# A change to a kernel

A Trainium2 kernel in raw Bass. Each change is traced through the code before it is run; then its result is given, and at the end why.

## The inputs

From the reference program:

~~~python
kernel_name = 'mk_decoder_postln_d2_seqx_r4_bc47c2'
~~~

The reference program's inputs, by name, type and shape:

~~~text
x: float32 [8, 100, 256]
ctx_1024: float32 [8, 361, 256]
mask_Bx1xSxS2_ik1: int32 [8, 1, 100, 361]
L0_attn_Wa_w: float32 [64, 256]
L0_attn_Wa_b: float32 [64]
L0_attn_B_w: float32 [64, 256]
L0_attn_C_w: float32 [256, 64]
L0_attn_D_w: float32 [256, 256]
L0_xattn_Wq: float32 [256, 256]
L0_xattn_bq: float32 [256]
L0_xattn_Wk: float32 [256, 256]
L0_xattn_bk: float32 [256]
L0_xattn_Wv: float32 [256, 256]
L0_xattn_bv: float32 [256]
L0_xattn_Wo: float32 [256, 256]
L0_xattn_bo: float32 [256]
L0_ffn_gate_w: float32 [8, 256]
L0_ffn_expert_w: float32 [8, 256, 256]
L0_ffn_expert_b: float32 [8, 256]
L0_ffn_combine_w: float32 [256, 256]
L1_attn_norm_w: float32 [4, 256]
L1_attn_W_in: float32 [4, 1024, 256]
L1_attn_conv_w: float32 [4, 512, 4]
L1_attn_conv_b: float32 [4, 512]
L1_attn_W_x: float32 [4, 96, 512]
L1_attn_W_dt: float32 [4, 512, 64]
L1_attn_b_dt: float32 [4, 512]
L1_attn_A_log: float32 [4, 512, 16]
L1_attn_D: float32 [4, 512]
L1_attn_W_out: float32 [4, 256, 512]
L1_xattn_Wq: float32 [256, 256]
L1_xattn_bq: float32 [256]
L1_xattn_Wk: float32 [256, 256]
L1_xattn_bk: float32 [256]
L1_xattn_Wv: float32 [256, 256]
L1_xattn_bv: float32 [256]
L1_xattn_Wo: float32 [256, 256]
L1_xattn_bo: float32 [256]
L1_ffn_clip_x: float32 [1]
L1_ffn_clip_down: float32 [1]
L1_ffn_w_gate: float32 [704, 256]
L1_ffn_w_up: float32 [704, 256]
L1_ffn_w_down: float32 [256, 704]
~~~

## The kernel

This version passes the check below. Parts that the changes do not touch are left out, as marked.

~~~python
from contextlib import ExitStack
import concourse.bass as bass
from concourse import mybir
ALU = mybir.AluOpType
ACT = mybir.ActivationFunctionType
F32 = mybir.dt.float32
BF16 = mybir.dt.bfloat16
I32 = mybir.dt.int32
AX = mybir.AxisListType
RMAX = bass.bass_isa.ReduceOp.max
B, S, D = 8, 100, 256
SK = 361
T = B * S
P = 128
KD = D // P
NST = 64
H, DK = 16, 16
# ... lines 18 to 23 left out
RK, NS, DC = 64, 16, 4
# ... lines 25 to 27 left out
I = 704
IC = 8
IP = I // IC
QMAX = 127.0
# ... lines 32 to 34 left out
ROUND = 12582912.0
# ... lines 36 to 41 left out
QUAD = 4
# ... lines 43 to 51 left out
AT = {
    "K": (0, 1),
    "K1": (6, 7),
    "V0": (2, 3, 4),
    "V": ((8, 18, 19), (10, 13, 14)),
    "Q": 9,
# ... lines 58 to 142 left out
def wait(eng, sem, value):
    if isinstance(value, int) and value <= 0:
        return
    eng.wait_ge(sem, value)
class Steps:
    def __init__(self, eng, sem):
        self.eng, self.sem, self.n = eng, sem, 0
    def mark(self, ins):
        ins.then_inc(self.sem, 1)
        self.n += 1
    def settle(self):
        self.eng.wait_ge(self.sem, self.n)
# ... lines 155 to 184 left out
        self.zt = region.take(2, D)
        self.x2 = region.take(2, D)
    def take_queries(self, region):
        self.x1 = region.take(2, D)
# ... lines 189 to 192 left out
def decoder(nc, inp, out):
    ctx = ExitStack()
    with ctx:
        def sem(name):
            return ctx.enter_context(nc.semaphore(name))
# ... lines 198 to 201 left out
        x_tok = sb("x_tok", [S, B, D])
# ... lines 203 to 212 left out
        stat = sb("stat", [P, 4, 24])
# ... lines 214 to 281 left out
        wg_f, wu_f = ffn.take(IC, D), ffn.take(IC, D)
        wd_f = ffn.take(KD, I)
        wg_q, wu_q = ffn.take(IC, D, dtype=BF16), ffn.take(IC, D, dtype=BF16)
        wd_q = ffn.take(KD, I, dtype=BF16)
# ... lines 286 to 292 left out
        hh = ffn.take(IC, T)
        hq = ffn.take(IC, T, dtype=BF16)
# ... lines 295 to 301 left out
        ld_attn, ld_moe, ld_ffn = (sem(n) for n in ("ld_attn", "ld_moe", "ld_ffn"))
# ... lines 303 to 306 left out
        n_stat, n_step, n_root = sem("n_stat"), sem("n_step"), sem("n_root")
        ab_full, dec_ready, h_ready, y_full, z1_ready, xt_full, xt_ready, xo_ready = (sem(n) for n in (
            "ab_full", "dec_ready", "h_ready", "y_full", "z1_ready", "xt_full", "xt_ready", "xo_ready"))
        z1_out = sem("z1_out")
        hstat = sb("hstat", [P, 2, 5, QUAD])
        anyv = sb("anyv", [P, 4])
        astep, vstep = Steps(nc.scalar, act_steps), Steps(nc.vector, dve_steps)
        N_CONST = 17
# ... lines 315 to 320 stand in the diff
            return (k + 1,) if r == 0 and 0 <= k + 1 < B else ()
        def fin(g, at):
            k, r = divmod(g - at, H)
            return (k - 1,) if r == 0 and 0 <= k - 1 < B else ()
        def keys_at(g, layer):
            for c in range(KD):
                for b in pre(g, AT["K"][c]):
# ... lines 328 to 331 left out
        def values_at(g, layer):
            for kc in range(KC):
                for b in pre(g, AT["V0"][kc]):
                    if b == 0:
                        yield b, kc
                for b in pre(g, AT["V"][layer][kc]):
                    if b > 0:
                        yield b, kc
        def has_head(v):
            return 0 <= v < B * H
        def has_quad(n):
            return 0 <= n < B * QUADS
        class Attn:
            def __init__(self, layer, rows):
                self.layer = layer
                self.steps = STEPS if layer == 0 else STEPS[H:]
# ... lines 348 to 373 left out
                self.x_ready, self.y_ready = sem(n + "x_ready"), sem(n + "y_ready")
                self.lg_ready = sem(n + "lg_ready")
                self.in_ready = sem(n + "in_ready")
# ... lines 377 to 379 left out
                self.out_ready = sem(n + "out_ready")
# ... lines 381 to 435 left out
            def wait_free(self, eng, b, name):
# ... lines 437 to 442 left out
                wait(eng, self.prod_free[k % 3], k // 3)
# ... lines 444 to 455 left out
        def load_attn(sp, layer):
            for dst, name in ((wq, "Wq"), (wk, "Wk"), (wv, "Wv"), (bq, "bq"), (bk, "bk")):
                sp.dma_start(dst[:], inp[f"L{layer}_{name}"]).then_inc(ld_attn, 16)
# ... lines 459 to 479 left out
        def step(ins):
            vstep.mark(ins)
            vstep.settle()
# ... lines 483 to 485 left out
        norms = Norms()
        def norm_start(par, z, whole=True, table=stat):
            V = nc.vector
            st = table[0:S, par]
            step(V.bn_stats(st[:, 0:6], z))
            V.memset(held[0:1, 0:1], 0.0)
            ins = V.bn_aggr(st[:, 6:8], st[:, 0:6])
            if whole:
                ins.then_inc(n_stat, 1)
                norms.begun += 1
            else:
                vstep.mark(ins)
        def norm_root(pool, par, many=1, table=stat):
            G_ = nc.gpsimd
            st = table[0:S, par:par + many]
            var, v, y, t = (st[:, :, k:k + 1] for k in (7, 8, 9, 10))
            n = norms.rooted = norms.rooted + 1
            def mark(ins, k):
                ins.then_inc(n_step, 1)
                pool.wait_ge(n_step, 5 * (n - 1) + k)
            pool.wait_ge(n_stat, n)
            mark(G_.tensor_scalar(v, var, LN_EPS, 1.0, ALU.add, ALU.mult), 1)
            mark(G_.tensor_tensor(y, v, cst[0:S, 3:4].rearrange("p (o a) -> p o a", o=1).to_broadcast([S, many, 1]),
                                  ALU.pow), 2)
            mark(G_.tensor_tensor(t, y, y, ALU.mult), 3)
            mark(G_.tensor_tensor(t, t, v, ALU.mult), 4)
            mark(G_.tensor_scalar(t, t, -0.5, 1.5, ALU.mult, ALU.add), 5)
            G_.tensor_tensor(y, y, t, ALU.mult).then_inc(n_root, 1)
        def norm_end(dve, par, z, dst, done, again=False):
            norms.ended += not again
# ... lines 516 to 521 stand in the diff
        a_bias = sem("a_bias")
        def table(act, which):
            act.add_instruction(mybir.InstLoadActFuncSet(
                name=nc.get_next_instruction_name(), act_func_set_id=which, engine=mybir.EngineType.Activation))
        def mm(outp, lhsT, rhs, first, last):
            return nc.tensor.matmul(outp, lhsT, rhs, start=first, stop=last)
        def pe_k(pe, a, b, par, c):
            if c == 0:
                half = 8 * (a.layer + 1)
                pe.wait_ge(a.ctx_in[par], half * b + half * (2 - par))
# ... lines 532 to 537 left out
        def pe_v(pe, a, b, par, kc):
            n = f"V{kc}"
# ... lines 540 to 558 left out
        def pe_scores(pe, a, n):
# ... lines 560 to 571 left out
            wait(pe, a.exp_ready, n * QUAD)
# ... lines 573 to 590 left out
        def pe_values(pe, a, n):
# ... lines 592 to 594 left out
            if qd == 0:
                a.wait_read(pe, b, "V2")
                wait(pe, a.cT_ready, b)
# ... lines 598 to 620 left out
        def pe_turn(pe, a, b, name, src):
            a.wait_free(pe, b, name)
            for k in range(KD):
                last = nc.tensor.transpose(ps[:, a.bank(b, name), k * S:(k + 1) * S], src[:, k * P:(k + 1) * P],
                                           ident[0:S, 0:S])
            last.then_inc(a.made(b, name), 1)
# ... lines 627 to 647 left out
        def pe_attn(pe, a, steps):
            for g in steps:
# ... lines 650 to 663 left out
                if a.layer == 0:
# ... lines 665 to 676 left out
                    for b in fin(g, AT["SM"]):
                        pe_sums(pe, a, b)
                    for b in fin(g, AT["O"]):
                        pe_o(pe, a, b, b % 2)
                    for b in fin(g, AT["XT"]):
                        pe.wait_ge(a.x_ready, b + 1)
                        pe_turn(pe, a, b, "XT", a.x2[0:S, b % 2])
                    for b in fin(g, AT["LG"]):
                        pe_logits(pe, a, b, b % 2)
                    for j in range(E // 2):
                        for b in fin(g, AT["E"][j]):
                            pe_experts(pe, a, b, b % 2, j)
                    for b in fin(g, AT["MT"]):
                        pe.wait_ge(a.so_free, 4 * (b + 1))
                        pe_turn(pe, a, b, "MT", mx[0:S, b % 2])
                    for b in fin(g, AT["CM"]):
                        pe_combine(pe, a, b, b % 2)
                else:
                    for b in pre(g, AT["1XT"]):
                        pe.wait_ge(a.in_ready, b + 1)
                        pe_turn(pe, a, b, "XT", a.x1[0:S, b % 2])
                    for b in pre(g, AT["1Q"]):
                        a.wait_read(pe, b, "XT")
                        pe_q(pe, a, b, b % 2)
                    for b in fin(g, AT["1O"]):
                        pe_o(pe, a, b, b % 2)
                    if g == H * B + 6:
# ... lines 704 to 710 stand in the diff
            for k in range(KD):
                mm(ps[0:S, YBANK[b], 0:D], xT0[:, k, b * S:(b + 1) * S], dw_[:, k, :], k == 0, False)
        def pe_xt(pe, b):
            pe.wait_ge(z1_out, b + 1)
            if b >= 2:
                pe.wait_ge(xt_ready, b - 1)
            elif b == 0:
                pe.wait_ge(h_ready, G)
                pe.wait_ge(consts, N_CONST)
            for k in range(KD):
                last = nc.tensor.transpose(ps[:, 2 + b % 2, k * S:(k + 1) * S], x_tok[:, b, k * P:(k + 1) * P],
                                           ident[0:S, 0:S])
            last.then_inc(xt_full, 1)
        def act_k(act, a, b, par, c):
            n = f"K{c}"
            a.wait_full(act, b, n)
            if c == 0:
                wait(act, a.s_full, (b - 1) * QUADS)
            nc.scalar.activation(a.kT[:, par, c], ps[:, a.bank(b, n), 0:SK], ACT.Identity,
                                 bias=bk[:, c:c + 1], scale=1.0).then_inc(a.freed(b, n), 1)
        def act_exp(act, a, v):
            n, i = divmod(v, QUAD)
            act.wait_ge(a.max_ready, 2 * n + i // 2 + 1)
            nc.scalar.activation(a.es[0:S, v % 8, 0:SK], ps[0:S, i, 0:SK], ACT.Exp,
                                 bias=hstat[0:S, n % 2, 0, i:i + 1], scale=1.0,
                                 accum_out=hstat[0:S, n % 2, 1, i:i + 1]).then_inc(a.exp_ready, 1)
        def act_probs(act, a, n, r):
# ... lines 738 to 740 left out
            wait(act, a.av_full, n - 1)
            nc.scalar.activation(a.aT[:, n % 2, r * QUAD * S:(r + 1) * QUAD * S], ps[:, a.bank(b, name), 0:QUAD * S],
                                 ACT.Copy).then_inc(a.freed(b, name), 1)
        def act_turn(act, a, b, name, dst, scale=1.0):
            a.wait_full(act, b, name)
            nc.scalar.activation(dst, ps[:, a.bank(b, name), 0:KD * S], ACT.Copy, scale=scale).then_inc(a.freed(b, name), 1)
        def act_attn(act, a, steps):
            for g in steps:
# ... lines 749 to 759 left out
                if a.layer == 0:
# ... lines 761 to 789 left out
                    for b in fin(g, AT["LG"]):
                        st = stat[0:S, b % 2]
                        act.wait_ge(a.lg_ready, b + 1)
                        nc.scalar.activation(probs[0:S, b % 2], ps[0:S, a.bank(b, "LG"), 0:E], ACT.Exp,
                                             bias=st[:, 12:13], scale=1.0,
                                             accum_out=st[:, 13:14]).then_inc(a.freed(b, "LG"), 1)
                    for j in range(E // 2):
                        for b in fin(g, AT["E"][j]):
                            a.wait_full(act, b, f"E{j}")
                            wait(act, a.so_free, b * 4 + j - 1)
                            nc.scalar.activation(so[0:S, j % 2], ps[0:S, a.bank(b, f"E{j}"), :], ACT.Tanh,
                                                 scale=0.5).then_inc(a.th_ready, 1)
# ... lines 802 to 805 left out
                else:
# ... lines 807 to 813 left out
                    for b in fin(g, AT["1FTc"]):
                        a.wait_full(act, b, "FT")
                        nc.scalar.activation(xT5[:, :, b * S:(b + 1) * S],
                                             ps[:, a.bank(b, "FT"), 0:KD * S].rearrange("p (k t) -> p k t", k=KD),
                                             ACT.Copy).then_inc(a.freed(b, "FT"), 1)
# ... lines 819 to 830 left out
        def gp_residual(pool, a, b):
            pool.wait_ge(a.in_ready, b + 1)
            nc.gpsimd.tensor_tensor(x_tok[:, b, :], a.x1[0:S, b % 2], bob[:, :], ALU.add).then_inc(xo2, 1)
        def pool_attn(pool, a):
            for g in a.steps:
                n, i = divmod(g, QUAD)
# ... lines 837 to 840 left out
                if a.layer == 0:
                    for b in pre(g, AT["xo"]):
                        pool.wait_ge(xt_full, b + 1)
                        nc.gpsimd.tensor_tensor(x_tok[:, b, :], x_tok[:, b, :], bob[:, :], ALU.add).then_inc(xo_ready, 1)
                    for at in ("N1", "N2"):
                        for b in fin(g, AT[at]):
# ... lines 847 to 850 left out
                    if g == AHEAD["gD"]:
                        pool.wait_ge(a.x_ready, B)
                        for c in range(CD):
                            gm_delta(pool, 0, 0, c)
                    if g == AHEAD["gB"][0]:
                        pool.wait_ge(gates_ready, B)
                        gm_bx(pool, 0)
                    if g == AHEAD["gB"][1]:
                        pool.wait_ge(a.so_free, 4 * B)
                        gm_bx(pool, 1)
# ... lines 861 to 870 stand in the diff
                G_.tensor_scalar(exp3[:, k], exb, 1.0, 1.0, ALU.mult, ALU.mult).then_inc(a_bias, 1)
                pool.wait_ge(a_bias, n)
            def left(k, n):
                G_.tensor_tensor(exb, exb, exp3[:, k], ALU.subtract).then_inc(a_bias, 1)
                pool.wait_ge(a_bias, n)
            pool.wait_ge(ld_exb, 16)
# ... lines 877 to 881 left out
            G_.memset(ones3[0:3, :], 1.0).then_inc(a_bias, 1)
# ... lines 883 to 891 left out
        def dve_v(dve, a, b, par, kc):
            n = f"V{kc}"
            r = rows(kc)
            a.wait_full(dve, b, n)
            if kc == 0:
                wait(dve, a.av_full, (b - 1) * QUADS)
# ... lines 898 to 902 left out
            nc.vector.tensor_tensor(v, ps[0:r, a.bank(b, n), 0:D].rearrange("p (h d) -> p h d", h=per),
                                    bvb[0:r, :].rearrange("p (h d) -> p h d", h=per), ALU.add).then_inc(a.freed(b, n), 1)
# ... lines 905 to 913 left out
        def dve_scale(dve, a, n, i, k):
            dve.wait_ge(a.exp_ready, n * QUAD + i + k)
            st = hstat[0:S, n % 2]
# ... lines 917 to 946 left out
        def dve_gates(dve, a, b, par):
            st = stat[0:S, par]
# ... lines 949 to 956 left out
            step(nc.vector.tensor_tensor(cmp2[0:S], cmp2[0:S], ltri[0:S], ALU.mult))
            step(nc.vector.tensor_tensor(cmp1[0:S], cmp1[0:S], cmp2[0:S], ALU.add))
            step(nc.vector.tensor_reduce(st[:, 16:24], cmp1[0:S], AX.X, ALU.add))
            nc.vector.scalar_tensor_tensor(pr, st[:, 16:24], float(TOP), pr, ALU.is_lt, ALU.mult).then_inc(gates_ready, 1)
            dve.wait_ge(gates_ready, b + 1)
        def dve_mix(dve, a, b, par, j):
            m, pr = mx[0:S, par], probs[0:S, par]
            dve.wait_ge(a.th_ready, b * 4 + j + 1)
            nc.vector.scalar_tensor_tensor(so[0:S, j % 2], so[0:S, j % 2], 1.0, ps[0:S, a.bank(b, f"E{j}"), :],
                                           ALU.add, ALU.mult).then_inc(a.freed(b, f"E{j}"), 1)
            a.wait_read(dve, b, f"E{j}")
            for e in (2 * j, 2 * j + 1):
                src = so[0:S, j % 2, (e % 2) * D:(e % 2 + 1) * D]
                if e == 0:
                    step(nc.vector.tensor_scalar(m, src, pr[:, 0:1], None, ALU.mult))
                    continue
                ins = nc.vector.scalar_tensor_tensor(m, src, pr[:, e:e + 1], m, ALU.mult, ALU.add)
# ... lines 974 to 976 left out
                else:
                    step(ins)
        def dve_resid(dve, a, b):
            z = a.zt[0:S, b % 2]
            a.wait_full(dve, b, "O")
            dve.wait_ge(xo2 if a.layer == 1 else xo_ready, b + 1)
            nc.vector.tensor_tensor(z, ps[0:S, a.bank(b, "O"), 0:D], x_tok[:, b, :],
                                    ALU.add).then_inc(a.freed(b, "O"), 1)
            a.wait_read(dve, b, "O")
            norm_start(b % 2, z)
        def query_rows(dve, a, b):
            t = a.x1[0:S, b % 2]
            p_read(dve, ROUNDS - G + b // GB, f"O{b % GB // 2}")
            if b >= 2:
                a.wait_read(dve, b - 2, "XT")
                dve.wait_ge(xo2, b - 1)
            step(nc.vector.tensor_tensor(t, x_tok[:, b, :], xm[:, b, :], ALU.add))
            norm_start(b % 2, t)
        def dve_attn(dve, a, steps):
            V = nc.vector
            for g in steps:
                dve_quad(dve, a, g)
                if a.layer == 1:
                    for b in pre(g, 2):
                        dve_mask(dve, a, b, b % 2)
                for b, kc in values_at(g, a.layer):
                    dve_v(dve, a, b, b % 2, kc)
                if a.layer == 0:
                    for b in pre(g, AT["Qc"]):
# ... lines 1006 to 1009 left out
                    for b in fin(g, AT["SM"]):
                        dve_sums(dve, a, b)
                    for b in fin(g, AT["N1"]):
                        dve_resid(dve, a, b)
                    for b in fin(g, AT["N1e"]):
                        norm_end(dve, b % 2, a.zt[0:S, b % 2], a.x2[0:S, b % 2], a.x_ready)
                    for b in fin(g, AT["LG"]):
                        a.wait_full(dve, b, "LG")
                        V.tensor_reduce(stat[0:S, b % 2, 12:13], ps[0:S, a.bank(b, "LG"), 0:E], AX.X, ALU.max,
                                        negate=True).then_inc(a.lg_ready, 1)
                    for b in fin(g, AT["G"]):
                        dve_gates(dve, a, b, b % 2)
                    for j in range(E // 2):
                        for b in fin(g, AT["M"][j]):
                            dve_mix(dve, a, b, b % 2, j)
                    for b in fin(g, AT["N2"]):
                        z = a.zt[0:S, b % 2]
                        a.wait_full(dve, b, "CM")
                        V.tensor_tensor(z, ps[0:S, a.bank(b, "CM"), 0:D], a.x2[0:S, b % 2],
                                        ALU.add).then_inc(a.freed(b, "CM"), 1)
# ... lines 1030 to 1034 left out
                    if g == AHEAD["vU"][1]:
                        vm_half(dve, 0, 1)
                    for b in fin(g, AT["N2e"]):
                        norm_end(dve, b % 2, a.zt[0:S, b % 2], x_tok[:, b, :], a.y_ready)
                        dve.wait_ge(a.y_ready, b + 1)
                        V.tensor_copy(xm[:, b, :], x_tok[:, b, :]).then_inc(a.out_ready, 1)
# ... lines 1041 to 1065 stand in the diff
        m_free = [sem("m_free6"), sem("m_free7")]
        m_acc, m_xc, m_sz = sem("m_acc"), sem("m_xc"), sem("m_sz")
        m_alog, m_aneg = sem("m_alog"), sem("m_aneg")
        m_dx, m_first, m_bcout = sem("m_dx"), sem("m_first"), sem("m_bcout")
        m_bin = [sem(f"m_bin{k}") for k in range(NQ)]
        m_cin = [sem(f"m_cin{k}") for k in range(NQ)]
# ... lines 1072 to 1077 left out
        PREP = (["T0", "T1", "X2", "X3", "Y2", "Y3", "X0", "X1", "DB"] + [f"D{c}" for c in range(CD)]
                + [f"X{e}" for e in range(CD, 2 * CD)])
# ... lines 1080 to 1097 left out
        def p_free(eng, m, n):
            if first(m, n):
                attn[0].wait_free(eng, 0, "m" + n)
            else:
                wait(eng, m_free[place[m, n] % 2], place[m, n] // 2)
# ... lines 1103 to 1161 left out
        def mam_sync(sp):
# ... lines 1163 to 1167 left out
            sp.wait_ge(attn[0].out_ready, B)
# ... lines 1169 to 1222 left out
        def pm_reduce(pe, unit):
            m, u = divmod(unit, UNITS)
            c, nq = divmod(u, NQ)
            if nq == 0:
                wait(pe, m_y2, CD * m + c - 1)
# ... lines 1228 to 1246 left out
        def guest_pe(pe, u):
# ... lines 1248 to 1256 left out
            if u == LAST["pXT"]:
                pe.wait_ge(a.in_ready, 1)
# ... lines 1259 to 1269 left out
        def guest_pool(pool, u):
            a = attn[1]
            if u == LAST["gZ"]:
# ... lines 1273 to 1275 left out
                nc.gpsimd.tensor_tensor(a.x1[0:S, 0], x_tok[:, 0, :], xm[:, 0, :], ALU.add).then_inc(guest_in, 1)
            if u == LAST["gX"]:
                norm_root(pool, 0)
                pool.wait_ge(n_root, norms.rooted)
                st = stat[0:S, 0]
                nc.gpsimd.tensor_scalar(a.x1[0:S, 0], a.x1[0:S, 0], st[:, 6:7], st[:, 9:10], ALU.subtract,
                                        ALU.mult).then_inc(a.in_ready, 1)
# ... lines 1283 to 1334 left out
        def am_square_first(act):
            act.wait_ge(attn[0].out_ready, GB)
# ... lines 1337 to 1343 left out
        def am_tap(act, c):
            p_read(act, 0, f"X{c}")
            nc.scalar.activation(xc[0][:, c], dx[:, c], ACT.Identity, bias=cvb[:, c:c + 1],
                                 scale=cvw[:, DC * c + DC - 1:DC * c + DC]).then_inc(m_acc, 1)
        def am_raw_step(act, c):
            n = f"D{c}"
            p_full(act, 0, n)
            nc.scalar.activation(delta[0][:, c], ps[:, p_bank(0, n), 0:GT], ACT.Identity, bias=bdt[:, c:c + 1],
                                 scale=1.0).then_inc(p_done(0, n), 1)
# ... lines 1353 to 1356 left out
        def am_square(act, m, g):
            if m < 2:
                act.wait_ge(attn[0].out_ready, B)
# ... lines 1360 to 1367 left out
            nc.scalar.activation(msq[0:S, 8:12], msq[0:S, 4:8], ACT.Exp, scale=-0.5).then_inc(m_rs, 1)
# ... lines 1369 to 1383 left out
        def am_turned(act, m):
            act.wait_ge(ld_w, 80 * (m // G + 1))
            for k in range(KD):
                n = f"T{k}"
                p_full(act, m, n)
                nc.scalar.activation(hT[:, k], ps[:, p_bank(m, n), 0:GT], ACT.Identity,
                                     scale=nw[:, k:k + 1]).then_inc(p_done(m, n), 1)
        def am_conv(act, m, g, c):
            n = f"X{c}"
            p_full(act, m, n)
            nc.scalar.activation(xc[g][:, c], ps[:, p_bank(m, n), 0:GT], ACT.Identity, bias=cvb[:, c:c + 1],
                                 scale=cvw[:, DC * c + DC - 1:DC * c + DC]).then_inc(m_acc, 1)
# ... lines 1396 to 1399 left out
        def am_conv_out(act, m, g, c):
            n = f"Y{c}"
            p_full(act, m, n)
            nc.scalar.activation(xc[g][:, c], ps[:, p_bank(m, n), 0:GT], ACT.Identity, bias=cvb[:, c:c + 1],
                                 scale=1.0).then_inc(p_done(m, n), 1)
        def am_taps(act, m, l, c):
# ... lines 1406 to 1408 left out
            for k in range(DC):
                last = nc.scalar.activation(taps[:, c - 2, k], ident[:, :], ACT.Identity,
                                            scale=cvw[:, DC * c + k:DC * c + k + 1])
# ... lines 1412 to 1430 left out
        def am_dbc(act, m):
            p_full(act, m, "DB")
            wait(act, m_bcout, 16 * m)
            nc.scalar.activation(dbc[0:RK + 2 * NS, :], ps[0:RK + 2 * NS, p_bank(m, "DB"), 0:GT],
                                 ACT.Copy).then_inc(p_done(m, "DB"), 1)
        def am_soft(act, m, g, c):
            n = f"D{c}"
            p_full(act, m, n)
            nc.scalar.activation(delta[g][:, c], ps[:, p_bank(m, n), 0:GT], ACT.Softplus, bias=bdt[:, c:c + 1],
                                 scale=1.0).then_inc(p_done(m, n), 1)
# ... lines 1441 to 1443 left out
        def am_skip(act, m, l):
            act.wait_ge(ld_w, 80 * (l + 1))
            wait(act, m_red, UNITS * m)
# ... lines 1447 to 1526 left out
        def gm_rstd(pool, m):
# ... lines 1528 to 1530 left out
            nc.gpsimd.tensor_scalar(t, s[:, 0:4], 1.0 / D, LN_EPS, ALU.mult, ALU.add).then_inc(m_rstd, 1)
# ... lines 1532 to 1535 left out
            nc.gpsimd.tensor_scalar(tmp, tmp, -0.5, 1.5, ALU.mult, ALU.add).then_inc(m_rstd, 1)
            pool.wait_ge(m_rstd, 5 * m + 4)
            nc.gpsimd.tensor_tensor(nrm4[0:S, :], r0, tmp, ALU.mult).then_inc(m_rstd, 1)
        def gm_root_first(pool):
# ... lines 1540 to 1543 left out
            nc.gpsimd.tensor_scalar(t, s[:, 0:4], 1.0 / D, LN_EPS, ALU.mult, ALU.add).then_inc(m_root, 1)
# ... lines 1545 to 1551 left out
            nc.gpsimd.tensor_scalar(tmp, tmp, -0.5, 1.5, ALU.mult, ALU.add).then_inc(m_root, 1)
# ... lines 1553 to 1566 left out
        def gm_bx(pool, unit):
# ... lines 1568 to 1571 left out
            wait(pool, m_scan, 2 * (unit - BX + 1))
# ... lines 1573 to 1583 left out
        def mam_pool(pool):
            pool.wait_ge(attn[0].out_ready, B)
# ... lines 1586 to 1607 left out
        def vm_conv(dve, m, g, c0):
            dve.wait_ge(m_acc, 2 * m + CD)
            for s in range(1, DC):
                for c in (c0, c0 + 1):
# ... lines 1612 to 1615 left out
                    ins = nc.vector.scalar_tensor_tensor(a3, x3, cvw[:, k:k + 1], a3, ALU.mult, ALU.add)
# ... lines 1617 to 1622 left out
        def vm_conv_first(dve, c0):
            dve.wait_ge(m_acc, c0 + 2)
            for s in range(1, DC):
                for c in (c0, c0 + 1):
# ... lines 1627 to 1629 left out
                    ins = nc.vector.scalar_tensor_tensor(a3, x3, cvw[:, k:k + 1], a3, ALU.mult, ALU.add)
# ... lines 1631 to 1639 left out
        def vm_half(dve, unit, h):
# ... lines 1641 to 1646 left out
            if on_dve(unit):
                nc.vector.tensor_tensor_scan(a, a, bx[:, unit % BX, w], 0.0, ALU.mult, ALU.add).then_inc(m_scan, 1)
# ... lines 1649 to 1651 left out
            else:
                nc.vector.tensor_tensor_scan(y, a, bx[:, unit % BX, w], 0.0, ALU.mult, ALU.add).then_inc(m_scan, 1)
        def vm_unit(dve, unit):
            wait(dve, m_red, unit - HS + 1)
# ... lines 1656 to 1666 left out
        def mam_dve(dve):
            dve.wait_ge(attn[0].out_ready, B)
# ... lines 1669 to 1686 left out
        axm = sb("axm", [P, B])
        xo2 = sem("xo2")
        def attn1_sync(sp):
# ... lines 1690 to 1694 left out
            for dst, name in ((wg_f[0:IP], "w_gate"), (wu_f[0:IP], "w_up"), (wd_f, "w_down")):
                sp.dma_start(dst, inp[name]).then_inc(ld_ffn, 16)
            sp.dma_start(clip[:, :], inp["clip"].to_broadcast([P, 2])).then_inc(ld_ffn, 16)
# ... lines 1698 to 1714 left out
        def dve_mask(dve, a, b, par):
            dve.wait_ge(a.ctx_in[par], 16 * b + 16 * (2 - par))
            v = a.vm[0:S, par]
            vstep.mark(nc.vector.tensor_scalar(v, a.mk[0:S, par], 0.0, None, ALU.is_equal))
            vstep.settle()
            vstep.mark(nc.vector.tensor_reduce(anyv[0:S, 2 + par:3 + par], v, AX.X, ALU.min))
            vstep.settle()
            vstep.mark(nc.vector.tensor_scalar(anyv[0:S, par:par + 1], anyv[0:S, 2 + par:3 + par], -1.0, 1.0,
                                               ALU.mult, ALU.add))
# ... lines 1724 to 1727 left out
            dve.wait_ge(m_zero, 2)
            dve_attn(dve, a, a.steps)
        clip = sb("clip", [P, 2])
        f_sig, f_wq, f_wt, f_wtc, f_amax, f_amaxed, f_xq = (sem(n) for n in (
            "f_sig", "f_wq", "f_wt", "f_wtc", "f_amax", "f_amaxed", "f_xq"))
        f_turned, f_top, f_xr, f_sg = (sem(n) for n in ("f_turned", "f_top", "f_xr", "f_sg"))
# ... lines 1734 to 1739 stand in the diff
        rg, ru = wsc[0:IP, 16:24], wsc[0:IP, 24:32]
        sd, rd = wsc[:, 32:34], wsc[:, 34:36]
        sx, rx, shx, rhx = (wsc[:, k:k + 1] for k in (36, 37, 38, 39))
        amx_in, amx_out = wsc[:, 40:42], wsc[:, 42:44]
        hmx = wsc[0:IP, 44:60]
        unround, top = wsc[:, 60:61], wsc[0:1, 61:63]
        zpair = (back_rows.zt[0:S], back_rows.x1[0:S], back_rows.x2[0:S])
        def pe_ffn_weights(pe):
            for t, (q, name) in enumerate(((wg_q, 1), (wu_q, 2))):
                pe.wait_ge(f_wq, 2 * name)
                for k in range(KD):
                    o = ps[:, 2 * t + k, :].bitcast(BF16)
                    for c in range(IC):
                        last = nc.tensor.transpose(o[:, c * IP:(c + 1) * IP], q[0:IP, c, k * P:(k + 1) * P],
                                                   identb[0:IP, 0:IP])
                    last.then_inc(f_wt, 1)
            pe.wait_ge(f_wq, 6)
            for half in range(2):
                pe.wait_ge(f_wtc, half + 1)
                o = ps[0:IP, half, :].bitcast(BF16)
                for c in range(4):
                    for k in range(KD):
                        last = nc.tensor.transpose(o[:, c * D + k * P:c * D + (k + 1) * P],
                                                   wd_q[:, k, (4 * half + c) * IP:(4 * half + c + 1) * IP],
# ... lines 1764 to 1770 left out
        def ffn_pe(pe):
            pe.wait_ge(attn[1].out_ready, B)
            attn[1].wait_read(pe, B - 1, "FT")
# ... lines 1774 to 1779 left out
            for n in range(FU):
# ... lines 1781 to 1783 left out
                wait(pe, f_sil, n - DEEP + 1)
                wait(pe, f_h, n - DEEP + 1)
# ... lines 1786 to 1791 left out
            for b in range(B):
                if b % GB == 0:
                    pe.wait_ge(f_hq, IC * (b // GB + 1))
# ... lines 1795 to 1800 left out
        def act_ffn_weights(act):
# ... lines 1802 to 1805 left out
            for half in range(2):
                act.wait_ge(f_wt, 5 + half)
                nc.scalar.activation(wdT[0:IP, 4 * half:4 * half + 4].rearrange("p c d -> p (c d)"),
                                     ps[0:IP, half, :].bitcast(BF16), ACT.Copy).then_inc(f_wtc, 1)
        def ffn_act(act):
            act.wait_ge(ld_ffn, 16 * 4)
            nc.scalar.activation(clip[:, :], clip[:, :], ACT.Sigmoid).then_inc(f_sig, 1)
            table(act, SET_SILU)
            for n in range(FU):
                if n in (0, 2):
                    g = n // 2
                    act.wait_ge(f_xr, g + 1)
                    nc.scalar.activation(xqT[:, :, g * GT:(g + 1) * GT], xT5[:, :, g * GT:(g + 1) * GT], ACT.Identity,
                                         bias=unround, scale=1.0).then_inc(f_xq, 1)
# ... lines 1820 to 1822 left out
                wait(act, f_h, n - DEEP + 1)
                nc.scalar.activation(sil[0:IP, n % DEEP], ps[0:IP, n % DEEP, 0:GT], ACT.Silu,
                                     scale=sg[:, n % IC:n % IC + 1]).then_inc(f_sil, 1)
            for n in range(FU):
                g, c = divmod(n, IC)
                t = slice(g * GT, (g + 1) * GT)
                act.wait_ge(f_r2, n + 1)
                nc.scalar.activation(hq[0:IP, c, t], hh[0:IP, c, t], ACT.Identity, bias=unround[0:IP],
                                     scale=1.0).then_inc(f_hq, 1)
            for b in range(B):
# ... lines 1833 to 1835 left out
                st = stat8[0:S, b]
                nc.scalar.activation(fo[0:S, b % 4], zpair[b // 2 % 3][:, b % 2], ACT.Identity, bias=st[:, 11:12],
                                     scale=st[:, 9:10]).then_inc(f_out, 1)
        def ffn_pool(pool):
            for n in range(FU):
                g, c = divmod(n, IC)
                t = slice(g * GT, (g + 1) * GT)
                pool.wait_ge(f_r1, n + 1)
                nc.gpsimd.tensor_scalar(hh[0:IP, c, t], hh[0:IP, c, t], ROUND + QMAX, ROUND - QMAX - 1, ALU.min,
                                        ALU.max).then_inc(f_r2, 1)
            for p in range(B // 2):
                norm_root(pool, 2 * p, 2, stat8)
                st = stat8[0:S, 2 * p:2 * p + 2]
                pool.wait_ge(n_root, norms.rooted)
                nc.gpsimd.tensor_tensor(st[:, :, 10:11], st[:, :, 6:7], st[:, :, 9:10],
                                        ALU.mult).then_inc(f_mean, 1)
# ... lines 1852 to 1875 stand in the diff
        def activation_scale(dve, k, scale, inv):
            dve.wait_ge(f_amaxed, k + 1)
            dve.wait_ge(f_sig, 1)
            step(nc.vector.scalar_tensor_tensor(scale, ps[:, 7, P:P + 1], 1.0 / QMAX, clip[:, k:k + 1], ALU.mult,
                                                ALU.mult))
            step(nc.vector.reciprocal(inv, scale))
        def h_peak(dve, n):
            g, c = divmod(n, IC)
            dve.wait_ge(f_h, n + 1)
            vstep.mark(nc.vector.tensor_reduce(hmx[:, n:n + 1], hh[0:IP, c, g * GT:(g + 1) * GT], AX.X, ALU.max,
                                               apply_absolute_value=True))
        def ffn_dve(dve):
            V = nc.vector
            step(V.memset(amx_in, 0.0))
            step(V.memset(unround, -ROUND))
            V.tensor_reduce(amx_in[0:S, 0:1], axm[0:S, :], AX.X, ALU.max).then_inc(f_amax, 1)
            dve_peak(dve, 0)
            activation_scale(dve, 0, sx, rx)
            attn[1].wait_read(dve, B - 1, "FT")
            for g in range(G):
                x = xT5[:, :, g * GT:(g + 1) * GT]
                step(V.tensor_scalar(x, x, rx, ROUND, ALU.mult, ALU.add))
                V.tensor_scalar(x, x, ROUND + QMAX, ROUND - QMAX - 1, ALU.min, ALU.max).then_inc(f_xr, 1)
                if g == 0:
                    vstep.mark(V.tensor_scalar(su, su, sx[0:IP], None, ALU.mult))
                    V.tensor_scalar(sg, sg, sx[0:IP], None, ALU.mult).then_inc(f_sg, 1)
# ... lines 1902 to 1912 left out
            V.tensor_reduce(amx_in[0:IP, 1:2], hmx, AX.X, ALU.max).then_inc(f_amax, 1)
            dve_peak(dve, 1)
            activation_scale(dve, 1, shx, rhx)
            for n in range(FU):
                g, c = divmod(n, IC)
                h = hh[0:IP, c, g * GT:(g + 1) * GT]
                V.tensor_scalar(h, h, rhx[0:IP], ROUND, ALU.mult, ALU.add).then_inc(f_r1, 1)
            dve.wait_ge(f_sdb, 1)
            step(V.tensor_scalar(sdb[0:S, :], ps[0:S, 6, 0:D], shx[0:S], None, ALU.mult))
            for p in range(B // 2):
# ... lines 1923 to 1925 left out
                wait(dve, f_out, 2 * p - 4)
# ... lines 1927 to 1935 left out
        def _(sp):
# ... lines 1937 to 1943 left out
            sp.dma_start(x_tok[:, :, :], inp["x_tok"]).then_inc(ld_tok, 16)
# ... lines 1945 to 1959 left out
        def _(pe):
# ... lines 1961 to 1991 left out
        def _(act):
# ... lines 1993 to 1997 left out
            for g in range(G):
                act.wait_ge(ab_full, g + 1)
                nc.scalar.activation(
                    dec[0:NST, g * GT:(g + 1) * GT].rearrange("p (b t) -> p b t", b=GB)[:, :, 1:S],
                    ps[0:NST, 2 * g, 0:GT].rearrange("p (b t) -> p b t", b=GB)[:, :, 1:S],
                    ACT.Sigmoid, bias=wab[0:NST, 0:1], scale=1.0).then_inc(dec_ready, 1)
# ... lines 2004 to 2015 left out
        def _(pool):
# ... lines 2017 to 2042 left out
            nc.gpsimd.affine_select(out=head8[:, :], in_=head8[:, :], compare_op=ALU.is_ge, fill=0.0, base=0,
                                    pattern=[[-DK, H // KD]], channel_multiplier=1).then_inc(consts, 1)
            pool.wait_ge(consts, 16)
            nc.gpsimd.affine_select(out=head8[:, :], in_=head8[:, :], compare_op=ALU.is_ge, fill=0.0,
                                    base=DK - 1, pattern=[[DK, H // KD]], channel_multiplier=-1).then_inc(consts, 1)
            pool_front(pool)
        @block.vector
        def _(dve):
# ... lines 2051 to 2053 left out
            for g in range(G):
                dve.wait_ge(dec_ready, g + 1)
                t = slice(g * GT, (g + 1) * GT)
                nc.vector.tensor_tensor_scan(hst[0:NST, t], dec[0:NST, t], ps[0:NST, 2 * g + 1, 0:GT], 0.0,
                                             ALU.mult, ALU.add).then_inc(h_ready, 1)
            dve.wait_ge(ld_tok, 16)
            for b in range(B):
                z = a.zt[0:S, b % 2]
                dve.wait_ge(y_full, b + 1)
                wait(dve, z1_out, b - 1)
                nc.vector.tensor_tensor(z, ps[0:S, YBANK[b], 0:D], x_tok[:, b, :], ALU.add).then_inc(z1_ready, 1)
# ... lines 2065 to 2134 left out
~~~

## The check

Each version is built for the chip and then run in the instruction-level simulator with its race detector on. The run must end, and the outputs must be finite and agree with the reference within bounds. A version can fail by a data race, a semaphore race, a deadlock, NaN or inf, wrong values, a read of memory that it has not written, or a refusal by the build. The simulator fills memory that was never written with NaN and refuses most reads of bytes that still belong to an earlier tile.

## Change 1, to the kernel above

~~~diff
--- before.py
+++ after.py
@@ -315,6 +315,8 @@
         N_ATTN, N_ATTN1, N_MOE = 8, 7 + 2 * QUAD, 3
         YBANK, YBEHIND = (4, 5, 0, 1, 4, 0, 1, 4), (None, None, None, None, 0, 2, 3, 4)
         STEPS = range(-H, H * (B + 1) + 6)
+        PEAKS_AT = (H + 3, 2 * H + 11, 4 * H + 3)
+        PIECES_AT = range(H + 7, H + 7 + 18 * QUAD, QUAD)
         EARLY, REST = STEPS[:5], STEPS[5:]
         def pre(g, at):
             k, r = divmod(g - at, H)
@@ -516,6 +518,10 @@
             st = stat[0:S, par]
             dve.wait_ge(n_root, norms.ended)
             nc.vector.tensor_scalar(dst, z, st[:, 6:7], st[:, 9:10], ALU.subtract, ALU.mult).then_inc(done, 1)
+        def norm_end_pool(pool, par, z, dst, done):
+            pool.wait_ge(n_root, norms.rooted)
+            st = stat[0:S, par]
+            nc.gpsimd.tensor_scalar(dst, z, st[:, 6:7], st[:, 9:10], ALU.subtract, ALU.mult).then_inc(done, 1)
         gates_ready = sem("gates_ready")
         held = sb("held", [1, 1])
         warm = sb("warm", [1, 1])
@@ -704,7 +710,7 @@
                         pe_ffn_weights(pe)
                     for b in fin(g, AT["1FT"]):
                         pe.wait_ge(a.x_ready, b + 1)
-                        pe_turn(pe, a, b, "FT", a.x2[0:S, b % 2])
+                        pe_turn(pe, a, b, "FT", x_tok[:, b, :])
         def pe_direct(pe, b):
             if YBEHIND[b] is not None:
                 pe.wait_ge(z1_ready, YBEHIND[b] + 1)
@@ -861,10 +867,14 @@
                 else:
                     for b in pre(g, AT["1x"]):
                         norm_root(pool, b % 2)
+                        norm_end_pool(pool, b % 2, a.x1[0:S, b % 2], a.x1[0:S, b % 2], a.in_ready)
                     for b in pre(g, AT["1xe"]):
                         gp_residual(pool, a, b)
                     for b in fin(g, AT["1N"]):
                         norm_root(pool, b % 2)
+                        norm_end_pool(pool, b % 2, a.zt[0:S, b % 2], x_tok[:, b, :], a.x_ready)
+                    if g in PIECES_AT:
+                        quantise_piece(pool, PIECES_AT.index(g))
         def pool_bias_parts(pool):
             G_ = nc.gpsimd
             def cast(k, n):
@@ -1041,25 +1051,23 @@
                 else:
                     for b in pre(g, AT["1x"]):
                         query_rows(dve, a, b)
-                    for b in pre(g, AT["1xe"]):
-                        norm_end(dve, b % 2, a.x1[0:S, b % 2], a.x1[0:S, b % 2], a.in_ready)
+                        norms.ended += 1
                     for b in fin(g, AT["1N"]):
                         dve_resid(dve, a, b)
-                    for b in fin(g, AT["1Ne"]):
-                        norm_end(dve, b % 2, a.zt[0:S, b % 2], a.x2[0:S, b % 2], a.x_ready)
+                        norms.ended += 1
                     for b in pre(g, AT["1Qc"]):
                         dve_q(dve, a, b, b % 2)
-                    if g >= H + 3 and (g - H - 3) % 8 == 0 and (g - H - 3) // 8 < 9:
-                        quantise_weight(dve, (g - H - 3) // 8)
+                    for w in range(3):
+                        if g == PEAKS_AT[w]:
+                            weight_scale(dve, w)
                     if g == H * (B - 1) + 10:
                         step(V.memset(onesf[:, :], 1.0))
                         vstep.mark(V.tensor_scalar(dgs[:, 0], ident[:, :], sd[:, 0:1], None, ALU.mult))
                         V.tensor_scalar(dgs[:, 1], ident[:, :], sd[:, 1:2], None, ALU.mult).then_inc(f_diag, 1)
                     for b in fin(g, AT["1A"]):
                         dve.wait_ge(a.x_ready, b + 1)
-                        vstep.mark(V.tensor_reduce(axm[0:S, b:b + 1], a.x2[0:S, b % 2], AX.X, ALU.max,
-                                                   apply_absolute_value=True))
-                        V.tensor_copy(x_tok[:, b, :], a.x2[0:S, b % 2]).then_inc(a.out_ready, 1)
+                        V.tensor_reduce(axm[0:S, b:b + 1], x_tok[:, b, :], AX.X, ALU.max,
+                                        apply_absolute_value=True).then_inc(a.out_ready, 1)
         ld_w, ld_wo = sem("ld_w"), sem("ld_wo")
         m_rs, m_rstd, m_h = sem("m_rs"), sem("m_rstd"), sem("m_h")
         m_full = sem("m_full")
@@ -1734,6 +1742,7 @@
         f_gu, f_sil, f_h, f_r1, f_r2, f_hq = (sem(n) for n in ("f_gu", "f_sil", "f_h", "f_r1", "f_r2", "f_hq"))
         f_diag, f_sdb, f_sdr, f_down, f_z, f_out = (sem(n) for n in ("f_diag", "f_sdb", "f_sdr", "f_down", "f_z", "f_out"))
         f_mean, f_shift = sem("f_mean"), sem("f_shift")
+        f_scaled, f_round, f_clamp = sem("f_scaled"), sem("f_round"), sem("f_clamp")
         f_stored = [sem(f"f_stored{k}") for k in range(4)]
         FU = G * IC
         sg, su = wsc[0:IP, 0:8], wsc[0:IP, 8:16]
@@ -1852,24 +1861,33 @@
                 pool.wait_ge(f_mean, p + 1)
                 nc.gpsimd.tensor_scalar(st[:, :, 11:12], st[:, :, 10:11], -1.0, 0.0, ALU.mult,
                                         ALU.add).then_inc(f_shift, 1)
-        def quantise_weight(dve, part):
-            V = nc.vector
-            w, part = divmod(part, 3)
-            f, q, scale, inv, n = ((wg_f[0:IP], wg_q[0:IP], sg, rg, IC), (wu_f[0:IP], wu_q[0:IP], su, ru, IC),
-                                   (wd_f, wd_q, sd, rd, KD))[w]
-            if part == 0:
-                if w == 0:
-                    dve.wait_ge(ld_ffn, 16 * 4)
-                step(V.tensor_reduce(scale, f, AX.X, ALU.max, apply_absolute_value=True))
-                step(V.tensor_scalar(scale, scale, 1.0 / QMAX, None, ALU.mult))
-                step(V.reciprocal(inv, scale))
-                return
-            for c in range((part - 1) * n // 2, part * n // 2):
-                vstep.mark(V.tensor_scalar(f[:, c], f[:, c], inv[:, c:c + 1], ROUND, ALU.mult, ALU.add))
-            h = slice((part - 1) * n // 2, part * n // 2)
-            vstep.settle()
-            step(V.tensor_scalar(f[:, h], f[:, h], ROUND + QMAX, ROUND - QMAX - 1, ALU.min, ALU.max))
-            V.tensor_scalar(q[:, h], f[:, h], -ROUND, None, ALU.add).then_inc(f_wq, 1)
+        weights = ((wg_f[0:IP], wg_q[0:IP], sg, rg, IC), (wu_f[0:IP], wu_q[0:IP], su, ru, IC),
+                   (wd_f, wd_q, sd, rd, KD))
+        def weight_scale(dve, w):
+            f, _, scale, inv, _ = weights[w]
+            if w == 0:
+                dve.wait_ge(ld_ffn, 16 * 4)
+            step(nc.vector.tensor_reduce(scale, f, AX.X, ALU.max, apply_absolute_value=True))
+            step(nc.vector.tensor_scalar(scale, scale, 1.0 / QMAX, None, ALU.mult))
+            step(nc.vector.reciprocal(inv, scale))
+            nc.vector.memset(held[0:1, 0:1], 0.0).then_inc(f_scaled, 1)
+        def quantise_piece(pool, k):
+            G_ = nc.gpsimd
+            w, k = divmod(k, 6)
+            half, pass_ = divmod(k, 3)
+            f, q, _, inv, n = weights[w]
+            h = slice(half * n // 2, (half + 1) * n // 2)
+            if pass_ == 0:
+                pool.wait_ge(f_scaled, w + 1)
+                for c in range(half * n // 2, (half + 1) * n // 2):
+                    last = G_.tensor_scalar(f[:, c], f[:, c], inv[:, c:c + 1], ROUND, ALU.mult, ALU.add)
+                last.then_inc(f_round, 1)
+            elif pass_ == 1:
+                pool.wait_ge(f_round, 2 * w + half + 1)
+                G_.tensor_scalar(f[:, h], f[:, h], ROUND + QMAX, ROUND - QMAX - 1, ALU.min, ALU.max).then_inc(f_clamp, 1)
+            else:
+                pool.wait_ge(f_clamp, 2 * w + half + 1)
+                G_.tensor_scalar(q[:, h], f[:, h], -ROUND, 1.0, ALU.add, ALU.mult).then_inc(f_wq, 1)
         def dve_peak(dve, k):
             dve.wait_ge(f_turned, k + 1)
             nc.vector.tensor_reduce(top[:, k:k + 1], ps[0:1, 7, 0:P], AX.X, ALU.max).then_inc(f_top, 1)
~~~

### Trace

1. The diff, hunk by hunk.
- Constants: `PEAKS_AT` = (19, 43, 67); `PIECES_AT` = 23, 27, ..., 91, eighteen values.
- `norm_end_pool`: the normalise on GpSimd, after `n_root >= norms.rooted`.
- PE `1FT`: transposes `x_tok[:, b, :]` instead of `a.x2`.
- Pool, layer 1: `norm_end_pool` after both `norm_root` calls (writing `a.x1` with `in_ready`, and `x_tok` with `x_ready`), plus `quantise_piece`.
- DVE, layer 1: both `norm_end` calls become `norms.ended += 1`; `weight_scale` replaces `quantise_weight`; `1A` reduces from `x_tok` and increments `out_ready`; the copy into `x_tok` is gone.
- New semaphores `f_scaled`, `f_round`, `f_clamp`.
- `weights`, `weight_scale` and `quantise_piece` replace the old body.

2. Does `norm_end_pool` wait for the right root? `norm_root` sets `n = norms.rooted + 1`, and its last instruction increments `n_root`. The call follows directly, so for any n the wait is `n_root >= n`. Only Pool increments it. The last multiply has then completed on all cores, and `st[:, 9:10]` is final. Column 6 comes from `bn_aggr`, whose `n_stat` increment was awaited by the same root. `guest_pool` already uses this form with two pointer scalars, so the operands are legal for the engine.

3. `a.x1`, query path. For b=3, `query_rows` writes `x1[1]` with a settled step after waiting for the XT read of b=1 and `xo2 >= 2`. The second wait means `gp_residual(1)` has read the slot. `bn_stats` is settled, then `bn_aggr` increments `n_stat`. Pool rewrites `x1[1]` in place and increments `in_ready`. PE's `1XT` and `gp_residual` both wait `in_ready >= 4`. The removed DVE wait protected no reader of `x1` there.

4. `a.zt` and `x_tok`, residual path. `dve_resid(b)` waits `xo2 >= b + 1`, reads `x_tok[:, b]`, and waits for its own completion through `wait_read`. `n_stat` follows, so Pool's write of `x_tok[:, b]` comes after that read. Pool's earlier `gp_residual` write completed before `xo2` rose. May `dve_resid(b+2)` overwrite `zt[b%2]` while Pool still reads it? `1A` for b waits `x_ready >= b + 1` on DVE, and the next use of that slot is 2H = 32 steps after `1N` of b. `1A` must fall inside the range ending at g = 149, so its offset is at most 21 for b=7. It therefore precedes that reuse.

5. FT and `1A` readers. PE waits `x_ready >= b + 1` before reading `x_tok[:, b]`, a [100, 256] slice shaped like the old source. DVE waits likewise before the reduce. For b=7 both wait for 8. `out_ready` rises once per b, eight in all, so `ffn_pe` waiting for `B` still gets its count, and it now covers the Pool write through DVE's wait.

6. `axm` lost its `vstep.mark`. Can `ffn_dve` read it early? Before `V.tensor_reduce(amx_in[0:S, 0:1], axm...)` stand two `step(V.memset(...))`, each waiting for a later DVE instruction to complete. The Trainium skill states that the VectorE queue is strict FIFO and that a semaphore or an intervening op removes the stale read. Here both lie between writer and reader, so this pair holds.

7. The scales. `weight_scale(w)` settles all three operations, then the `held` memset gives `f_scaled` = 1, 2, 3 at g = 19, 43, 67. Pool's first piece for w sits at 23, 47, 71 and waits for w+1. The DMA wait of 64 on `ld_ffn` is before w=0 on DVE and reaches Pool through `f_scaled`. It also orders Pool after DVE's earlier history for aliased region bytes. `sd` for `dgs` is read at g=122, after 67. The later rescaling of `su` and `sg` does not touch the `inv` that Pool reads.

8. The pieces by hand. k=0: w=0, half 0, pass 0; columns 0..3 rounded, `f_round` = 1. k=1 waits 1, `f_clamp` = 1. k=2 waits 1, `f_wq` = 1. k=9: w=1, half 1, pass 0, columns 4..7, `f_round` = 4. k=10 waits 2+1+1 = 4. k=17: w=2, half 1, pass 2, waits `f_clamp >= 6`, `f_wq` = 6. For `wd_f` n=2, so each half is one column and `last` is defined. Does one increment cover four instructions? Each Q7 core starts N+1 only after its share of N, and the partitions match, so all-core completion of the last covers the earlier ones. PE waits 2, 4, 6 at g=134, after g=91.

9. Values and legality. The old arithmetic order is kept: multiply and add ROUND, clamp, subtract ROUND. The final `* 1.0` changes nothing, and integers up to 128 in magnitude are exact in bf16. All operands are SBUF. Min/max and add/mult immediate forms, and the cast output through such a form, already appear on Pool. Nothing printed forbids a pointer scalar paired with an immediate.

10. The shared statistics row is the serious question. `pre` at `1x` handles b=k+1, while `fin` at `1N` handles b=k-1: same parity, same `stat` row. For k=4, `query_rows(5)` and `dve_resid(3)` both use `stat[0:S, 1]`. DVE formerly passed `norm_end` between the two. Now `bn_aggr` of one could rewrite columns 6 and 7 while Pool reads them for the other. `xo2 >= 4` in `dve_resid(3)` does not cover batch 5.

11. Other paths can order it. If `1x` comes first, PE's `1XT` waits `in_ready >= 6`. Any PE result after that which DVE awaits, such as O(3), the Q for `dve_q(5)`, or a quad's scores, carries the ordering. Within one g PE issues XT before O. If `1N` comes first, `1FT` on PE or `1A` on DVE waits `x_ready >= 4`. The offsets `1x`, `1XT`, `1O`, `1N`, `1A` are on omitted lines, so the chain cannot be completed. No printed line shows it broken.

12. Deadlock? Pool now produces `in_ready` at `1x`, no later than before, and `x_ready` at `1N` from a root it already awaited. `f_scaled` comes from DVE at g=19, four steps before Pool needs it. Nothing in `weight_scale` waits on a piece. `norms.ended` still counts each norm, and no remaining layer-1 wait reads it. No cycle appears.

13. Weighing. Counts, values and buffer ownership hold. The riskiest new access is Pool's read of `st[:, 6:7]` against DVE's next same-parity `bn_aggr`, likely closed by `pe.wait_ge(a.in_ready, b + 1)` and by `dve.wait_ge(a.x_ready, b + 1)` at `1A`, subject to unseen offsets. A pass is forecast; a data race on that row is the main alternative.

Verdict before the run: it passes the check (chance of passing: 66 in 100).

### Result

The version failed with a data race.

~~~text
RaceCondition: Single-core race (core 0)
WRITE(stat) without proper synchronization with prior op READ(stat) which is Pool instruction #498, but this WRITE is only synchronized with Pool instructions through #497.
Prior Instruction I-9795 :  PL TensorScalarPtr wait:S[n_stat]>=27 out=[dt.float32@stat_set+8:[[96, 100], [1, 1]]] in=[dt.float32@stat_set+7:[[96, 100], [1, 1]], 0.00001, 1] op0=AluOpType.add reverse0=False op1=AluOpType.mult reverse1=False apply_transpose=False is_tensor_scalar_addr=False is_scalar_tensor_tensor=False is_tensor_tensor_scan=False negate_second_output=False  update:S[n_step]++1
Current Instruction I-12946 : DVE BNStatsAggregate out=[dt.float32@stat_set+6:[[96, 100], [1, 2]]] in=[dt.float32@stat_set:[[96, 100], [1, 6]]]  update:S[n_stat]++1
~~~

## Trying a fix

Step 10 found it: DVE's `bn_aggr` writes columns 6 and 7 (`stat_set+6`, row 0) while Pool #498, the root waiting `n_stat>=27`, reads column 7; DVE is ordered only through #497. The repair makes each layer-1 norm await its row's previous Pool normalise.

~~~diff
--- before.py
+++ after.py
@@ -487,4 +487,9 @@
                 self.begun = self.rooted = self.ended = 0
         norms = Norms()
+        row_done = {}
+        def claim_row(dve, par, done, count):
+            if par in row_done:
+                dve.wait_ge(*row_done[par])
+            row_done[par] = (done, count)
         def norm_start(par, z, whole=True, table=stat):
             V = nc.vector
@@ -994,4 +999,6 @@
                                     ALU.add).then_inc(a.freed(b, "O"), 1)
             a.wait_read(dve, b, "O")
+            if a.layer == 1:
+                claim_row(dve, b % 2, a.x_ready, b + 1)
             norm_start(b % 2, z)
         def query_rows(dve, a, b):
@@ -1002,4 +1009,5 @@
                 dve.wait_ge(xo2, b - 1)
             step(nc.vector.tensor_tensor(t, x_tok[:, b, :], xm[:, b, :], ALU.add))
+            claim_row(dve, b % 2, a.in_ready, b + 1)
             norm_start(b % 2, t)
         def dve_attn(dve, a, steps):
~~~

`in_ready` or `x_ready` rises only when `norm_end_pool` has read columns 6 and 9, so the wait covers the root's read as well. The record follows DVE's own order, whichever of `1x` and `1N` comes first, and batch 0 is covered by `xo2`. Pool finishes each earlier norm from an `n_stat` already given, so a deadlock is unlikely. The main risk is a second race hidden by the first, perhaps on left-out lines. Chance of passing: 77 in 100.

The patched version passed the check.

The run confirms that ordering the row's owners clears this race; the patched version was not run on a chip. The patch cures the fault and gives up DVE starting a norm on a row while Pool still normalises that row's previous one.

"each layer-1 norm" is too wide: `if par in row_done` gives a row's first claim no wait. `in_ready` does not rise only from `norm_end_pool`: `guest_pool` raises it for batch 0.

## Why change 1 failed

The Trainium skill's overview says that engines run in parallel and are ordered only through semaphores. Before the change, `norm_end` on DVE waited `dve.wait_ge(n_root, norms.ended)`, so DVE could not pass on to the row's next owner until Pool had finished its root. `norms.ended += 1` is a build-time count that emits no instruction. A chip could be harmed as well, since Pool could use another batch's mean or variance.

The trace in hindsight. Step 10 named the right hazard and both kinds of owner, and found `xo2` insufficient. Step 11 then went wrong: "Any PE result after that which DVE awaits, such as O(3) ... carries the ordering", closed with "No printed line shows it broken". It assumed that PE turned the newer query before producing the O that DVE awaited. `wait_full` on O covers only PE work up to that O, and "Within one g PE issues XT before O" says nothing when the two fall in different steps. Its other branch, `x_ready` at `1A`, orders the residual's reads but comes too late when the query owns the row first. The offsets are on left-out lines, so which owner came first in the reported pair is not shown.

The printed diff had the evidence: both removed `norm_end` calls carried the `n_root` wait, and nothing before `norm_start` replaced it. Step 3 asked only about readers of `x1` when weighing that removed wait, and step 13 turned an unproved chain into a pass; its "buffer ownership hold" is false for the `stat` row. The recounts of pieces and semaphores in steps 7 and 8 hold.

To carry over. When a consumer's work moves to another engine, list every buffer that the removed wait protected, small statistics rows included, and require a wait, or a proved chain of waits, that orders the last read of each before its next overwrite. A hazard identified but not closed by such a wait or chain should count as open.
